# A change to a kernel

A Trainium2 kernel in Tile for eight cores. Each change is traced through the code before it is run; then its result is given, and at the end why.

## The inputs

From the reference program:

~~~python
kernel_name = 'mk_macaron_d1_jaxref_r4_137a34'
_drawn_inputs = setup_float32
def setup_float32(seed: int=0):
    np.random.seed(seed)
    _w = jnp.asarray
    def _L0_attn_setup():
        import jax, jax.numpy as jnp
        import numpy as np
        B, N, C = (4, 1370, 256)
        H, DH = (16, C // 16)
        N_ROPE = 1369
        def _rotate_half(x):
            x1, x2 = jnp.split(x, 2, axis=-1)
            return jnp.concatenate([-x2, x1], axis=-1)
        def _rope_apply(x, sin, cos):
            return x * cos + _rotate_half(x) * sin
        key = jax.random.key(0)
        ks = jax.random.split(key, 7)
        return {'x': jax.random.normal(ks[0], (B, N, C), dtype=jnp.float32), 'sin': jax.random.normal(ks[1], (N_ROPE, DH), dtype=jnp.float32), 'cos': jax.random.normal(ks[2], (N_ROPE, DH), dtype=jnp.float32), 'w_qkv': jax.random.normal(ks[3], (C, 3 * C), dtype=jnp.float32) * C ** (-0.5), 'b_qkv': jax.random.normal(ks[4], (3 * C,), dtype=jnp.float32) * 0.02, 'w_proj': jax.random.normal(ks[5], (C, C), dtype=jnp.float32) * C ** (-0.5), 'b_proj': jax.random.normal(ks[6], (C,), dtype=jnp.float32) * 0.02}
    _L0_attn_in = _L0_attn_setup()
    def _L0_ffn_setup():
        import jax, jax.numpy as jnp
        import numpy as np
        B, T, D, F_FF, E, TOP_K = (8, 512, 256, 1024, 8, 2)
        CAP_FACTOR = 1.25
        key = jax.random.key(0)
        ks = jax.random.split(key, 7)
        s = 0.02
        return {'x': jax.random.normal(ks[0], (B, T, D), dtype=jnp.float32), 'w_router': jax.random.normal(ks[1], (D, E), dtype=jnp.float32) * s, 'b_router': jnp.zeros((E,), dtype=jnp.float32), 'w1': jax.random.normal(ks[2], (E, D, F_FF), dtype=jnp.float32) * s, 'b1': jnp.zeros((E, F_FF), dtype=jnp.float32), 'w2': jax.random.normal(ks[3], (E, F_FF, D), dtype=jnp.float32) * s, 'b2': jnp.zeros((E, D), dtype=jnp.float32)}
    _L0_ffn_in = _L0_ffn_setup()
    _d = {'L0_attn_x': _L0_attn_in['x'], 'L0_attn_sin': _L0_attn_in['sin'], 'L0_attn_cos': _L0_attn_in['cos'], 'L0_attn_w_qkv': _L0_attn_in['w_qkv'], 'L0_attn_b_qkv': _L0_attn_in['b_qkv'], 'L0_attn_w_proj': _L0_attn_in['w_proj'], 'L0_attn_b_proj': _L0_attn_in['b_proj'], 'L0_ffn_w_router': _L0_ffn_in['w_router'], 'L0_ffn_b_router': _L0_ffn_in['b_router'], 'L0_ffn_w1': _L0_ffn_in['w1'], 'L0_ffn_b1': _L0_ffn_in['b1'], 'L0_ffn_w2': _L0_ffn_in['w2'], 'L0_ffn_b2': _L0_ffn_in['b2']}
    _x0 = _d['L0_attn_x']
    _d['L0_attn_x'] = jax.random.normal(jax.random.fold_in(jax.random.key(0), 1), (2, 2048, 256), dtype=_x0.dtype)
    del _x0
    return _d
def setup_float32(seed=0):
    import zlib
    import numpy as np
    out = dict(_drawn_inputs(seed))
    spreads = {'L0_ffn_b_router': (0.0, 0.1), 'L0_ffn_b1': (0.0, 0.318), 'L0_ffn_b2': (0.0, 0.1)}
    factors = {}
    for name, (base, spread) in spreads.items():
        noise = np.random.default_rng([zlib.crc32(name.encode()), seed]).standard_normal(out[name].shape)
        drawn = base * np.exp(spread * noise) if base else spread * noise
        out[name] = jnp.asarray(drawn.astype(out[name].dtype))
    for name, factor in factors.items():
        out[name] = (out[name] * factor).astype(out[name].dtype)
    return out
def setup_inputs():
    return {k: jnp.asarray(v).astype(jnp.bfloat16) for k, v in setup_float32(0).items()}
~~~

## The kernel

This version passes the check below. Parts that the changes do not touch are left out, as marked.

~~~python
import numpy as np
import ml_dtypes
import concourse.bass as bass
from concourse import mybir
from concourse.kernels.custom_comms.mesh import tile_mesh_allgather_device, tile_mesh_alltoall_device
from contextlib import nullcontext
from concourse.libnrt import PhysicalAddress, get_dma_mask_from_physical, logical_to_physical_core_id
BF = mybir.dt.bfloat16
F32 = mybir.dt.float32
U32 = mybir.dt.uint32
ALU = mybir.AluOpType
ACTF = mybir.ActivationFunctionType
AX = mybir.AxisListType
GROUPS = [list(range(8))]
CAP = 640
def input_shard_spec():
    return {}
NS = 112
SAFE = (75.0 * 4.0) ** 2
# ... lines 20 to 25 stand in the diff
    ustrict = (p[:, None] < p[None, :]).astype(np.float32)
    ones = np.ones((128, 128))
    perm = ((p[:, None] == p[None, :] + 16) & (p[None, :] % 32 < 16)).astype(np.float32)
    bsel = np.zeros((128, 8))
    for r in range(128):
        bsel[r, (r // 32) + (0 if r % 32 < 16 else 4)] = 1.0
    return np.concatenate([ident, ustrict, ones, perm, bsel], axis=1).astype(ml_dtypes.bfloat16)
def kernel(tc, ins, outs):
    nc = tc.nc
    x, out = ins["L0_attn_x"][:], outs[0][:]
    V, A, P, T, SP = nc.vector, nc.scalar, nc.gpsimd, nc.tensor, nc.sync
    pid = nc.sync.partition_id()
# ... lines 38 to 40 left out
    iota_d = nc.inline_tensor(np.repeat(np.arange(1.0, NS + 1), 8)[None, :].astype(ml_dtypes.bfloat16), name="ciota")
    pre_d = nc.inline_tensor(np.concatenate([np.ones((679, 16)), np.zeros((679, 16))], axis=1).astype(ml_dtypes.bfloat16), name="cpre")
    mk_d = nc.inline_tensor((np.arange(8)[None, :] < np.arange(8)[:, None]).astype(ml_dtypes.bfloat16), name="mkc")
    with (
        tc.sbuf_pool(name="w", bufs=1) as wp,
        tc.sbuf_pool(name="sb", bufs=1) as sb,
        tc.sbuf_pool(name="rot", bufs=2) as rp,
# ... lines 48 to 51 left out
        tc.manual_schedule(engines={ENG_PE, mybir.EngineType.SP}),
    ):
        def ps_big(dtype=F32):
            return big.tile([128, 1024], dtype, name="psb", tag="big")
        def ps_acc():
            return accp.tile([128, 512], F32, name="psa", tag="acc")
        xb = sb.tile([128, 4, 256], BF, name="xb")
        xv = x.rearrange("b n d -> (b n) d").rearrange("(i p c) d -> c p i d", c=8, p=128)
        SP.dma_start(out=xb[:], in_=xv[bass.ds(pid, 1)].squeeze(0))
        wrb = wp.tile([128, 2, 8], BF, name="wrb")
        A.dma_start(out=wrb[:], in_=ins["L0_ffn_w_router"][:].rearrange("(k p) e -> p k e", p=128))
        cb = wp.tile([128, 520], BF, name="cb")
        A.dma_start(out=cb[:], in_=cb_d[:, :])
        ident, ustrict, ones, perm = (cb[:, k * 128:(k + 1) * 128] for k in range(4))
        bsel = cb[:, 512:520]
        identf = wp.tile([128, 128], F32, name="identf")
        P.tensor_copy(out=identf[:], in_=ident)
        brt = wp.tile([128, 8], BF, name="brt")
        A.dma_start(out=brt[:], in_=ins["L0_ffn_b_router"][:].partition_broadcast(128))
        io8 = wp.tile([128, 42], F32, name="io8")
        A.dma_start(out=io8[:], in_=sm_d[:, :])
# ... lines 73 to 75 left out
        SP.dma_start(out=maskc[:], in_=mk_d[bass.ds(pid, 1), :].squeeze(0).partition_broadcast(128))
        iotaE = wp.tile([128, NS, 8], BF, name="iotaE")
        SP.dma_start(out=iotaE[:].rearrange("p s e -> p (s e)"), in_=iota_d[0, :].partition_broadcast(128))
# ... lines 79 to 82 left out
        def load_expert(e, gate=None):
            d = SP.dma_start(out=w1t[e], in_=ins["L0_ffn_w1"][e].rearrange("(k p) f -> p k f", p=128))
            if gate is not None:
                tc.add_manual_dep(d.ins, gate.ins.name, mybir.DependencyInfo(mybir.DependencyClass.Sync, mybir.DependencyReason.DATA), reason="weights behind the choice exchange")
            SP.dma_start(out=w2t[e], in_=ins["L0_ffn_w2"][e].rearrange("(c p) d -> p c d", p=128))
        b1r = wp.tile([64, 128], BF, name="b1r")
        b2t = wp.tile([128, 8, 256], BF, name="b2t")
        wqkv = wp.tile([128, 2, 768], BF, name="wqkv")
        bqkv = wp.tile([1, 768], BF, name="bqkv")
        bpt = wp.tile([1, 256], BF, name="bpt")
        wpj = wp.tile([128, 4, 256], BF, name="wpj")
        csd = dp.tile([2048, 32], BF, name="csd")
# ... lines 95 to 101 stand in the diff
            SP.dma_start(out=csd[0:679, :], in_=pre_d[:, :])
            SP.dma_start(out=csd[679:2048, 0:16], in_=ins["L0_attn_cos"][:, :])
            SP.dma_start(out=csd[679:2048, 16:32], in_=ins["L0_attn_sin"][:, :])
        def late_loads(gate):
            for e in range(1, 8):
                load_expert(e, gate)
                gate = None
# ... lines 109 to 111 left out
            SP.dma_start(out=csn[:], in_=csv[bass.ds(pid, 1)].squeeze(0))
            SP.dma_start(out=bpt[:], in_=ins["L0_attn_b_proj"][:].unsqueeze(0))
            wpv = ins["L0_attn_w_proj"][:].rearrange("(g h d) c -> h d g c", g=4, h=4)
            for h in range(4):
                SP.dma_start(out=wpj[32 * h:32 * h + 16, :, :], in_=wpv[h])
        mhalf = wp.tile([128, 4], F32, name="mhalf")
        P.memset(mhalf[:], -0.5)
# ... lines 119 to 125 stand in the diff
            w = ps_big()
            for _ in range(n):
                T.matmul(w[:, 0:512], lhsT=src[:, 0:128], rhs=src[:, 0:512], start=True, stop=True)
        pcs0 = ps_acc()
        for k in range(2):
            T.matmul(pcs0[:, 0:8], lhsT=ones, rhs=wrb[:, k, :], start=(k == 0), stop=(k == 1))
        wc = wp.tile([128, 2, 8], F32, name="wc")
        V.scalar_tensor_tensor(out=wc[:], in0=pcs0[:, 0:8].unsqueeze(1).to_broadcast([128, 2, 8]), scalar=-1.0 / 256, in1=wrb[:], op0=ALU.mult, op1=ALU.add)
        wch = wp.tile([128, 2, 8], BF, name="wch")
        V.tensor_copy(out=wch[:], in_=wc[:])
        wcl = wp.tile([128, 2, 8], BF, name="wcl")
        V.tensor_tensor(out=wcl[:], in0=wc[:], in1=wch[:], op=ALU.subtract)
        def stats(src, i, mv):
            st = rp.tile([128, 6], F32, name="st", tag="st")
            V.bn_stats(out=st[:], in_=src[:, i, :])
            V.bn_aggr(out=mv[:, i, :], in_=st[:])
        def rstd(mv, rs, sl):
            n = len(range(*sl.indices(4)))
            V.tensor_scalar(out=rs[:, sl], in0=mv[:, sl, 1], scalar1=1e-5, scalar2=None, op0=ALU.add)
            P.tensor_tensor(out=rs[:, sl], in0=rs[:, sl], in1=mhalf[:, 0:n], op=ALU.pow)
        class St:
            pass
        def alloc_state(nm):
            s = St()
            for n_, sh, dt_ in (("mv", [128, 4, 2], F32), ("rs", [128, 4], F32), ("lg", [128, 4, 8], F32), ("mx", [128, 4, 8], F32), ("ix", [128, 4, 8], U32),
                                ("ixf", [128, 4, 2], F32), ("m0", [128, 4, 8], BF), ("m1", [128, 4, 8], BF), ("mm", [128, 4, 8], BF),
# ... lines 152 to 166 stand in the diff
                    for k in range(2):
                        T.transpose(out=pt[:, (j * 2 + k) * 128:(j * 2 + k + 1) * 128], in_=src[:, i, k * 128:(k + 1) * 128], identity=ident)
                for q, cp in enumerate(cps):
                    cp(out=xt[:, q * n * 128:(q + 1) * n * 128], in_=pt[:, q * n * 128:(q + 1) * n * 128])
            for i in tl:
# ... lines 172 to 185 stand in the diff
            V.tensor_tensor(out=lg[:, sl, :], in0=lg[:, sl, :], in1=brt[:].unsqueeze(1).to_broadcast(sh), op=ALU.add)
            for i in tl:
                V.max(out=mx[:, i, :], in_=lg[:, i, :])
            for i in tl:
                V.max_index(out=ix[:, i, :], in_max=mx[:, i, :], in_values=lg[:, i, :])
            V.tensor_copy(out=s.ixf[:, sl, :], in_=ix[:, sl, 0:2])
            V.tensor_tensor(out=s.m0[:, sl, :], in0=iota8[:, 0:n, :], in1=s.ixf[:, sl, 0:1].to_broadcast(sh), op=ALU.is_equal)
            V.tensor_tensor(out=s.m1[:, sl, :], in0=iota8[:, 0:n, :], in1=s.ixf[:, sl, 1:2].to_broadcast(sh), op=ALU.is_equal)
            s.last = V.tensor_tensor(out=s.mm[:, sl, :], in0=s.m0[:, sl, :], in1=s.m1[:, sl, :], op=ALU.add)
        def side(s, src, tl, gate=None):
            n = len(tl)
            sl = slice(tl[0], tl[-1] + 1, tl[1] - tl[0])
            sh = [128, n, 8]
            def after(ins, what):
                if what is not None:
                    tc.add_manual_dep(ins.ins, what.ins.name, mybir.DependencyInfo(mybir.DependencyClass.NoSync, mybir.DependencyReason.DATA), reason="behind the critical chain")
            after(V.tensor_tensor(out=s.gt[:, sl, :], in0=s.lg[:, sl, :], in1=s.mx[:, sl, 0:1].to_broadcast(sh), op=ALU.subtract), s.last)
            for q, i in enumerate(tl):
                after(V.tensor_scalar(out=s.xn[:, i, :], in0=src[:, i, :], scalar1=s.mv[:, i, 0:1], scalar2=s.rs[:, i:i + 1], op0=ALU.subtract, op1=ALU.mult), s.last if q < 2 else gate)
            s.exp = A.activation(out=s.gt[:, sl, :], in_=s.gt[:, sl, :], func=ACTF.Exp)
            after(V.tensor_reduce(out=s.gs[:, sl], in_=s.gt[:, sl, :], axis=AX.X, op=ALU.add), gate)
            V.reciprocal(out=s.gs[:, sl], in_=s.gs[:, sl])
            V.tensor_tensor(out=s.gt[:, sl, :], in0=s.gt[:, sl, :], in1=s.gs[:, sl].unsqueeze(2).to_broadcast(sh), op=ALU.mult)
# ... lines 209 to 216 left out
        def experts(xn, wb, fin, cnt, slow, hooks={}):
# ... lines 218 to 230 left out
            ST = sb.tile([128, 4, 8, 128], BF, name="ST", tag="ST")
            def st_build(i):
                pst = accp.tile([128, 1024], BF, name="psst", tag="acc")
                for e in range(8):
                    T.transpose(out=pst[:, e * 128:(e + 1) * 128], in_=Sw[:, i, :, e], identity=ident)
                if i % 2 == 0:
                    V.tensor_copy(out=ST[:NS, i], in_=pst[:NS].rearrange("p (e t) -> p e t", e=8))
                else:
                    A.copy(out=ST[:NS, i], in_=pst[:NS].rearrange("p (e t) -> p e t", e=8))
            hsb, gl = {}, {}
            def w1_stage(e):
                h = ps_big()
                hv = h[:].rearrange("p (c s) -> p c s", s=128)
                hsb[e] = rp.tile([128, 8, NS], F32, name="hsb", tag="hsb")
                gl[e] = rp.tile([128, 8, NS], BF, name="gl", tag="gl")
                for c in range(8):
                    for k in range(2):
                        T.matmul(hv[:, c, 0:NS], lhsT=w1t[e][:, k, c * 128:(c + 1) * 128], rhs=bufT[k][(0, 0, 1, 1, 2, 2, 2, 2)[e]][:, (0, 1, 0, 1, 0, 1, 2, 3)[e], :], start=(k == 0), stop=(k == 1))
                for q in range(2):
                    V.tensor_tensor(out=hsb[e][:, 4 * q:4 * q + 4, :], in0=hv[:, 4 * q:4 * q + 4, 0:NS], in1=b1c[:, e * 8 + 4 * q:e * 8 + 4 * q + 4].unsqueeze(2).to_broadcast([128, 4, NS]), op=ALU.add)
                    last_gelu[0] = A.activation(out=gl[e][:, 4 * q:4 * q + 4, :], in_=hsb[e][:, 4 * q:4 * q + 4, :], func=ACTF.Gelu)
            w1_stage(0)
            w1_stage(1)
            st_build(0)
            st_build(1)
            y = []
            obs = {}
            def w2_stage(e):
# ... lines 259 to 269 stand in the diff
                if e == 1:
                    st_build(2)
                    st_build(3)
                if e in hooks:
# ... lines 274 to 286 stand in the diff
            kw_ = rp.tile([128, 4], BF, name="kw", tag="kw")
            V.tensor_copy(out=kw_[:], in_=wb[:, :, bass.ds(e, 1)].squeeze(2))
            w1s = SS[:, 1024:3072].rearrange("p (k f) -> p k f", k=2)
            V.tensor_copy(out=w1s, in_=w1all[:, bass.ds(e, 1)].squeeze(1))
            w2s = SS[:, 3072:5120].rearrange("p (c f) -> p c f", c=8)
            V.tensor_copy(out=w2s, in_=w2all[:, bass.ds(e, 1)].squeeze(1))
            b1s = sb.tile([128, 8], F32, name="b1s", tag="b1s")
            V.tensor_copy(out=b1s[:], in_=b1c[:].rearrange("p (e c) -> p e c", c=8)[:, bass.ds(e, 1)].squeeze(1))
            b2s = SS[:, 6912:7168]
            V.tensor_copy(out=b2s, in_=b2t[:, bass.ds(e, 1)].squeeze(1))
            Se = SS[:, 0:1024].rearrange("p (w i s) -> p w i s", w=2, i=4)
            V.memset(Se, 0.0)
            V.tensor_tensor(out=Se[:, 0, :, 0:NS], in0=iotaE[:, :, 0].unsqueeze(1).to_broadcast([128, 4, NS]), in1=ks[:].unsqueeze(2).to_broadcast([128, 4, NS]), op=ALU.is_equal)
            V.tensor_tensor(out=Se[:, 1, :, 0:NS], in0=Se[:, 0, :, 0:NS], in1=kw_[:].unsqueeze(2).to_broadcast([128, 4, NS]), op=ALU.mult)
# ... lines 301 to 303 left out
            be = SS[:, 6656:6912].rearrange("p (k s) -> p k s", k=2)
# ... lines 305 to 307 left out
            STe = SS[:, 6144:6656].rearrange("p (i t) -> p i t", i=4)
# ... lines 309 to 313 left out
            ge = SS[:, 5120:6144].rearrange("p (c s) -> p c s", c=8)
            for c in range(8):
                A.activation(out=ge[:, c, :], in_=hv[:, c, :], func=ACTF.Gelu, bias=b1s[:, c:c + 1])
            for c in range(8):
                T.matmul(pm[:, 0:256], lhsT=ge[:, c, :], rhs=w2s[:, c, :], start=(c == 0), stop=(c == 7))
            oe = rp.tile([128, 256], BF, name="oe", tag="oe")
            V.tensor_tensor(out=oe[:], in0=pm[:, 0:256], in1=b2s, op=ALU.add)
            for i in range(4):
                T.matmul(pm[:, i * 256:(i + 1) * 256], lhsT=STe[:, i, :], rhs=oe[:], start=True, stop=True)
            V.tensor_tensor(out=acc[:], in0=acc[:], in1=pm[:].rearrange("p (i d) -> p i d", i=4), op=ALU.add)
        def ffn(s, src, acc, fin, nm, last_tl, warm_src, after_recv=None, mid=lambda: None, wrap=nullcontext, finish=None, **kw):
            mm, gt, gs, xn = s.mm, s.gt, s.gs, s.xn
            mall = sb.tile([128, 8, 32], BF, name="mall", tag="mall")
            tile_mesh_allgather_device(tc, mall[:], mm[:].rearrange("p i e -> p (i e)"), "R p f -> S p R f", replica_groups=GROUPS)
            rhs2 = sb.tile([128, 4, 16], BF, name="rhs2", tag="rhs2")
            V.tensor_copy(out=rhs2[:, :, 8:16], in_=mm[:])
            warm(11, warm_src)
            with nc.allow_low_precision(reason="small integer counts, exact in bf16"):
                gate = V.tensor_reduce(out=rhs2[:, :, 0:8], in_=mall[:].rearrange("p c (i e) -> p i e c", e=8), axis=AX.X, op=ALU.add)
            side(s, src, last_tl, gate)
# ... lines 334 to 340 stand in the diff
            r2 = rhs2[:].rearrange("p i e -> p (i e)")
            T.matmul(pp[:, 0:64], lhsT=ustrict, rhs=r2, start=True, stop=False, skip_group_check=True)
            T.matmul(pp[:, 16:64], lhsT=ones, rhs=r2[:, 0:48], start=False, stop=False, skip_group_check=True)
            T.matmul(pp[:, 32:64], lhsT=ones, rhs=r2[:, 0:32], start=False, stop=False, skip_group_check=True)
            T.matmul(pp[:, 48:64], lhsT=ones, rhs=r2[:, 0:16], start=False, stop=False, skip_group_check=True)
            ppv = pp[:, 0:64].rearrange("p (i e) -> p i e", e=16)
            for c in range(8):
                T.matmul(ppv[:, :, 0:8], lhsT=ident, rhs=mym[:, c, :].rearrange("p (i e) -> p i e", e=8), start=False, stop=(c == 7), skip_group_check=True)
            kp = sb.tile([128, 4, 8], BF, name="kp", tag="kp")
            V.scalar_tensor_tensor(out=kp[:], in0=ppv[:, :, 0:8], scalar=CAP - 0.5, in1=mm[:], op0=ALU.is_lt, op1=ALU.mult)
            warm(3, warm_src)
            pcnt = ps_acc()
            for i in range(4):
                T.matmul(pcnt[:, 0:8], lhsT=ones, rhs=kp[:, i, :], start=(i == 0), stop=(i == 3))
            warm(2, warm_src)
            key = sb.tile([128, 4, 8], BF, name="key", tag="key")
            V.scalar_tensor_tensor(out=key[:], in0=ppv[:, :, 8:16], scalar=1.0, in1=kp[:], op0=ALU.add, op1=ALU.mult)
            keyf = sb.tile([128, 4, 8], F32, name="keyf", tag="keyf")
            build_s(key)
            V.scalar_tensor_tensor(out=keyf[:], in0=ppv[:, :, 8:16], scalar=1.0, in1=kp[:], op0=ALU.add, op1=ALU.mult)
            W = sb.tile([128, 4, 8], F32, name="W", tag="W")
            V.tensor_tensor(out=W[:], in0=gt[:], in1=kp[:], op=ALU.mult)
            V.tensor_reduce(out=gs[:], in_=W[:], axis=AX.X, op=ALU.add)
            V.tensor_scalar(out=gs[:], in0=gs[:], scalar1=1e-6, scalar2=None, op0=ALU.max)
            V.reciprocal(out=gs[:], in_=gs[:])
            wb = sb.tile([128, 4, 8], BF, name="wb", tag="wb")
            V.scalar_tensor_tensor(out=wb[:], in0=W[:], scalar=0.5, in1=gs[:].unsqueeze(2).to_broadcast([128, 4, 8]), op0=ALU.mult, op1=ALU.mult)
            def slow():
                with tc.If(ovf[0] > NS):
                    pm = ps_big()
                    with tc.For_i(0, 4):
                        V.tensor_scalar(out=keyf[:], in0=keyf[:], scalar1=float(-NS), scalar2=None, op0=ALU.add)
                        with tc.For_i(0, 8) as e:
                            one_expert(e, xn, keyf, wb, acc, pm)
                    P.memset(Sw[:, :, NS:128, :], 0.0)
            with wrap() as cc:
                experts(xn, wb, fin, pcnt[0:1, 0:8], slow, hooks={7: mid}, **kw)
                if finish:
                    finish(cc)
        last_gelu = [None]
        sa = alloc_state("a")
        x1 = sb.tile([128, 4, 256], F32, name="x1")
        xta = front_a(sa, xb, [0, 1, 2, 3], False, (A.copy, A.copy))
        front_b(sa, [0, 1, 2, 3], xta, False)
        b1c = wp.tile([128, 64], F32, name="b1c")
# ... lines 386 to 391 stand in the diff
        bqr = wp.tile([1, 4, 128], BF, name="bqr")
        csr = wp.tile([128, 2, 2, 8, 16], BF, name="csr")
        bcol = wp.tile([128, 8], F32, name="bcol")
        cst = wp.tile([128, 2, 256], BF, name="cst")
        def regroup(dst, dstr, src):
            for g in range(4):
                s = src.rearrange("p (q g h d) -> p g h q d", q=2, g=4, h=4)[:, g]
                d = dst[:, g].rearrange("p (h q d) -> p h q d", h=4, q=2)
# ... lines 400 to 403 left out
        def qkv_prep_pool(gate):
            late_loads(gate)
            A.copy(out=x1[:], in_=xb[:])
# ... lines 407 to 409 left out
            P.tensor_copy(out=csr[:], in_=csn[:].rearrange("p u (s d) -> p u s d", s=2).unsqueeze(3).to_broadcast([128, 2, 2, 8, 16]))
        def qkv_prep_pe():
            pbias = ps_big()
            for g in range(4):
                T.matmul(pbias[:, g:g + 1], lhsT=bqk[0:1, g, :], rhs=ones[0:1, 0:1], start=True, stop=True)
                T.matmul(pbias[:, 4 + g:5 + g], lhsT=bqr[0:1, g, :], rhs=ones[0:1, 0:1], start=True, stop=True)
# ... lines 416 to 418 left out
            A.copy(out=bcol[:], in_=pbias[:, 0:8])
            A.copy(out=cst[:], in_=pbias[:, 512:1024].rearrange("p (s j) -> p s j", s=2))
        mv1 = sb.tile([128, 4, 2], F32, name="mv1")
        rs1 = sb.tile([128, 4], F32, name="rs1")
        xn1 = sb.tile([128, 4, 256], BF, name="xn1", tag="hi")
        xnT = sb.tile([128, 2, 2, 256], BF, name="xnT", tag="lo")
        snd, rcv, kz, v1 = [], [], [], []
        for u in range(2):
            snd.append(sb.tile([128, 8, 192], BF, name=f"snd{u}"))
# ... lines 428 to 461 stand in the diff
                for k in range(2):
                    T.transpose(out=ptb[:, k * 256 + b * 128:k * 256 + (b + 1) * 128], in_=xn1[:, 2 * b + u, k * 128:(k + 1) * 128], identity=ident)
            (V.tensor_copy if u else A.copy)(out=xnT[:, u], in_=ptb[:, 0:512].rearrange("p (k t) -> p k t", k=2))
        def send_pair(u):
            tile_mesh_alltoall_device(tc, rcv[u][:], snd[u][:], replica_groups=GROUPS)
            P.tensor_copy(out=v1[u][:, :, :, 0:16], in_=rcv[u][:, :, 128:192].rearrange("p r (a d) -> p r a d", d=16))
        def v_part(u, b, hold={}):
            if b == 0:
                hold[u] = ps_acc()
            pv = hold[u]
            T.matmul(pv[:, b * 256:(b + 1) * 256], lhsT=ones[0:1, :], rhs=bqkv[0:1, 512:768], start=(b == 0), stop=False, skip_group_check=True)
            for k in range(2):
                T.matmul(pv[:, b * 256:(b + 1) * 256], lhsT=xnT[:, u, k, b * 128:(b + 1) * 128], rhs=wqkv[:, k, 512:768], start=False, stop=(k == 1), skip_group_check=True)
            if b == 1:
                (V.tensor_copy if u else A.copy)(out=snd[u][:].rearrange("p (b g) f -> p b g f", b=2)[:, :, :, 128:192], in_=pv[:].rearrange("p (b g d) -> p b g d", b=2, g=4))
        def qk_part(u, g):
            pq = ps_acc()
            for w_, o_ in ((wqk, 0), (wqr, 256)):
                for k in range(2):
                    T.matmul(pq[:, o_:o_ + 256], lhsT=w_[:, k, g, :], rhs=xnT[:, u, k, :], start=(k == 0), stop=(k == 1))
            qa = rp.tile([128, 2, 128], BF, name="qa1", tag="qa1")
            qr = rp.tile([128, 2, 128], BF, name="qr1", tag="qr1")
            for q, d_ in ((0, qa), (1, qr)):
                V.scalar_tensor_tensor(out=d_[:], in0=pq[:, q * 256:(q + 1) * 256].rearrange("p (b j) -> p b j", b=2), scalar=bcol[:, 4 * q + g:4 * q + g + 1], in1=cst[:, q:q + 1, u * 128:(u + 1) * 128].to_broadcast([128, 2, 128]), op0=ALU.add, op1=ALU.mult)
            P.tensor_tensor(out=snd[u][:].rearrange("p (b g) f -> p g b f", b=2)[:, g, :, 0:128], in0=qa[:], in1=qr[:], op=ALU.add)
        def qkv_pair(u):
            sv = snd[u][:].rearrange("p (b g) f -> p g b f", b=2)
            cv = [cst[:, w:w + 1, u * 128:(u + 1) * 128] for w in range(2)]
            for gp in range(2):
                pqa = ps_big()
                pqr = ps_big() if gp else [ps_acc(), ps_acc()]
                for gg in range(2):
# ... lines 494 to 496 left out
                    for w_, d_ in ((wqk, da), (wqr, dr)):
                        for k in range(2):
                            T.matmul(d_, lhsT=w_[:, k, g, :], rhs=xnT[:, u, k, :], start=(k == 0), stop=(k == 1))
                qa = rp.tile([128, 2, 2, 128], BF, name="qa", tag="qa")
                qr = rp.tile([128, 2, 2, 128], BF, name="qr", tag="qr")
                for gg in range(2):
                    g = gp * 2 + gg
                    dr = pqr[:, gg * 512:gg * 512 + 256] if gp else pqr[gg][:, 0:256]
                    A.activation(out=qa[:, gg], in_=pqa[:, gg * 512:gg * 512 + 256].rearrange("p (b j) -> p b j", b=2), func=ACTF.Identity, bias=bcol[:, g:g + 1])
                    V.scalar_tensor_tensor(out=qr[:, gg], in0=dr.rearrange("p (b j) -> p b j", b=2), scalar=bcol[:, 4 + g:5 + g], in1=cv[1].to_broadcast([128, 2, 128]), op0=ALU.add, op1=ALU.mult)
                V.tensor_tensor(out=qa[:].rearrange("p g b j -> p (g b) j"), in0=qa[:].rearrange("p g b j -> p (g b) j"), in1=cv[0].to_broadcast([128, 4, 128]), op=ALU.mult)
                V.tensor_tensor(out=sv[:, gp * 2:gp * 2 + 2, :, 0:128], in0=qa[:], in1=qr[:], op=ALU.add)
            for b in range(2):
                v_part(u, b)
            send_pair(u)
        def kz_part(u, a, b, cp, alloc=ps_acc):
            pk = alloc()
            n = (b - a) * 128
            T.matmul(pk[:, 0:n], lhsT=perm, rhs=rcv[u][:, a:b, 0:128], start=True, stop=True)
            cp(out=kz[u][:, a:b, :], in_=pk[:, 0:n].rearrange("p (r j) -> p r j", j=128))
# ... lines 517 to 523 stand in the diff
        tr_pair(1)
        qk_part(1, 0)
# ... lines 526 to 533 stand in the diff
        oaccs = {}
        oqs = [sb.tile([128, 16, 32], BF, name=f"oq{q}") for q in range(2)]
        for q in range(2):
            P.memset(oqs[q][:], 0.0)
        def qk_mm(scs, kcol, q):
            for h in range(4):
                T.matmul(scs[h // 2][:, (h % 2) * 512:(h % 2 + 1) * 512], lhsT=kcol[32 * h:32 * h + 32, :], rhs=q[32 * h:32 * h + 32], start=True, stop=True)
        def queries(qb):
            return rcv[qb // 2][:, :, (qb % 2) * 64:(qb % 2 + 1) * 64]
        def qk_stage(qb, kt):
            scs = [ps_big(), ps_big()]
            qk_mm(scs, kz[kt // 8][:, kt % 8, :], queries(qb))
            return scs
        def exp_stage(scs):
            pes = []
            for pr in range(2):
                pe = ppool.tile([128, 1024], BF, name="pe", tag="pe")
                A.activation(out=pe[:], in_=scs[pr][:], func=ACTF.Exp, scale=0.25)
                pes.append(pe)
            return pes
        sq = SS[:, 0:2048].rearrange("p (u r j) -> p u r j", u=2, r=8)
        nm = sb.tile([8, 5], F32, name="nm")
        def norm_chunk(c):
            pn = ps_acc()
# ... lines 558 to 571 left out
        def true_max(pes_last):
            pm, pa = ps_big(), ps_acc()
# ... lines 574 to 625 left out
        def pv_stage(qb, kt, pes):
# ... lines 627 to 629 left out
            for h in range(4):
                T.matmul(oaccs[qb][32 * h:32 * h + 32, :], lhsT=v1[u][:, r, h, :], rhs=pes[h // 2][:, (h % 2) * 512:(h % 2 + 1) * 512],
                         start=(kt == 0), stop=(kt == 15), skip_group_check=True)
        def normalise(qb):
            os_ = rp.tile([128, 16, 32], F32, name="os", tag="os")
            V.transpose(out=os_[:].rearrange("p a b -> p (a b)"), in_=oaccs[qb][:])
            rd = rp.tile([128, 16], F32, name="rd", tag="rd")
            V.reciprocal(out=rd[:], in_=os_[:, :, 16])
            oq = oqs[qb % 2]
            V.tensor_tensor(out=oq[:, :, 0:16], in0=os_[:, :, 0:16], in1=rd[:].unsqueeze(2).to_broadcast([128, 16, 16]), op=ALU.mult)
            on = rp.tile([128, 8, 64], BF, name="on", tag="on")
            V.transpose(out=on[:].rearrange("p r j -> p (r j)"), in_=oq[:].rearrange("p a b -> p (a b)"))
            tile_mesh_alltoall_device(tc, ro[:, :, qb * 64:(qb + 1) * 64], on[:], replica_groups=GROUPS)
        def proj_parts(u):
            parts = []
            for b in range(2):
                i, hold = 2 * b + u, {}
                def first(b=b, hold=hold):
                    hold["pj"] = ps_acc()
                    T.matmul(hold["pj"][:, 0:256], lhsT=ones[0:1, :], rhs=bpt[:], start=True, stop=False)
                def one(g, b=b, i=i, hold=hold):
                    T.matmul(hold["pj"][:, 0:256], lhsT=ro[:, b * 4 + g, u * 128:(u + 1) * 128], rhs=wpj[:, g, :], start=False, stop=(g == 3))
                    if g == 3:
                        V.tensor_tensor(out=x2[:, i, :], in0=x1[:, i, :], in1=hold["pj"][:, 0:256], op=ALU.add)
                parts += [first] + [lambda g=g, one=one: one(g) for g in range(4)]
# ... lines 655 to 675 stand in the diff
                pv_stage(*prev)
                if prev[1] == 15:
# ... lines 678 to 703 stand in the diff
        xtd = front_a(sc_, x2, [1, 3], True, (A.copy, A.copy))
        front_b(sc_, [1, 3], xtd, True)
        oall = [sb.tile([128, 8, 256], BF, name=f"oall{i}", tag=("oall0", "oall1", "ro", "v1all")[i]) for i in range(4)]
        ov = out.rearrange("b n d -> (b n) d").rearrange("(i p c) d -> i p c d", c=8, p=128)
        order = (0, 2, 1, 3)
        lands = [oall[i][:, 1:8, :] for i in order]
        def send_out(cc):
            for arm in tc.SwitchCoreId([mybir.EngineType.Pool, mybir.EngineType.SP, mybir.EngineType.Activation], n=128):
# ... lines 712 to 725 stand in the diff
~~~

## The check

Each version is built for the chip and then run in the instruction-level simulator with its race detector on. The run must end, and the outputs must be finite and agree with the reference within bounds. A version can fail by a data race, a semaphore race, a deadlock, NaN or inf, wrong values, a read of memory that it has not written, or a refusal by the build. The simulator fills memory that was never written with NaN and refuses most reads of bytes that still belong to an earlier tile. Tile gives a tile its slot at its first write; tiles of one tag take their slots in the order in which the code first writes them, while other ready work may be reordered; a deadlock over slots is found when the kernel is built.

## Change 1, to the kernel above

~~~diff
--- before.py
+++ after.py
@@ -20,6 +20,9 @@
 ENG_PE = mybir.EngineType.PE
 def phys(logical):
     return PhysicalAddress.from_phys(logical_to_physical_core_id(logical))
+def mask_bits(src, dst):
+    mask = get_dma_mask_from_physical(src, dst)
+    return [b for b in range(16) if mask >> b & 1]
 def _consts():
     p = np.arange(128)
     ident = np.eye(128)
@@ -95,7 +98,9 @@
         csn = wp.tile([128, 2, 32], BF, name="csn")
         SP.dma_start(out=b1r[:], in_=ins["L0_ffn_b1"][:].rearrange("e (c f) -> (e c) f", c=8))
         load_expert(0)
-        SP.dma_start(out=b2t[:].rearrange("p e d -> p (e d)"), in_=ins["L0_ffn_b2"][:].rearrange("e d -> (e d)").partition_broadcast(128))
+        SS = sb.tile([128, 8192], BF, name="SS")
+        b2r = SS[0:1, 0:2048]
+        SP.dma_start(out=b2r, in_=ins["L0_ffn_b2"][:].rearrange("e d -> (e d)").unsqueeze(0))
         def qkv_loads():
             SP.dma_start(out=wqkv[:], in_=ins["L0_attn_w_qkv"][:].rearrange("(k p) f -> p k f", p=128))
             SP.dma_start(out=bqkv[:], in_=ins["L0_attn_b_qkv"][:].unsqueeze(0))
@@ -119,7 +124,6 @@
         P.memset(wpj[:], 0.0)
         v1all = sb.tile([128, 2, 8, 4, 32], BF, name="v1all", tag="v1all")
         P.memset(v1all[:], 1.0)
-        SS = sb.tile([128, 8192], BF, name="SS")
         S, Sw = (SS[:, o_:o_ + 4096].rearrange("p (i s e) -> p i s e", i=4, e=8) for o_ in (0, 4096))
         P.memset(Sw[:, :, NS:128, :], 0.0)
         def warm(n, src):
@@ -152,15 +156,23 @@
                                 ("gt", [128, 4, 8], F32), ("gs", [128, 4], F32), ("xn", [128, 4, 256], BF), ("lo", [128, 4, 256], BF), ("hi", [128, 4, 256], BF)):
                 setattr(s, n_, sb.tile(sh, dt_, name=n_ + nm, tag=n_))
             return s
+        def wide_parts(src, tl, xt, cps):
+            parts = []
+            for j, i in enumerate(tl):
+                def one(k, j=j, i=i, hold={}):
+                    if k == 0:
+                        hold[j] = ps_acc()
+                    T.transpose(out=hold[j][:, k * 128:(k + 1) * 128], in_=src[:, i, k * 128:(k + 1) * 128], identity=identf[:])
+                    if k == 1:
+                        cps[j](out=xt[:, j * 256:(j + 1) * 256], in_=hold[j][:, 0:256])
+                parts += [lambda one=one: one(0), lambda one=one: one(1)]
+            return parts
         def front_a(s, src, tl, wide, cps):
             n = len(tl)
             xt = sb.tile([128, n * 256], F32 if wide else BF, name="xt", tag=f"xt{n}")
             if wide:
-                for j, i in enumerate(tl):
-                    pt = ps_acc()
-                    for k in range(2):
-                        T.transpose(out=pt[:, k * 128:(k + 1) * 128], in_=src[:, i, k * 128:(k + 1) * 128], identity=identf[:])
-                    cps[j](out=xt[:, j * 256:(j + 1) * 256], in_=pt[:, 0:256])
+                for f_ in wide_parts(src, tl, xt, cps):
+                    f_()
             else:
                 pt = ps_big(BF)
                 for j, i in enumerate(tl):
@@ -172,14 +184,19 @@
                 stats(src, i, s.mv)
             rstd(s.mv, s.rs, slice(tl[0], tl[-1] + 1, tl[1] - tl[0]))
             return xt
-        def front_b(s, tl, xt, wide):
+        def logit_parts(n, xt, ws, pl):
+            seq = [(w_, k) for w_ in ws for k in range(2)]
+            def one(j, q):
+                w_, k = seq[q]
+                T.matmul(pl[:, j * 8:(j + 1) * 8], lhsT=xt[:, (j * 2 + k) * 128:(j * 2 + k + 1) * 128], rhs=w_[:, k, :], start=(q == 0), stop=(q == len(seq) - 1))
+            return [lambda j=j, q=q: one(j, q) for j in range(n) for q in range(len(seq))]
+        def front_b(s, tl, xt, wide, pl=None):
             n = len(tl)
             sl = slice(tl[0], tl[-1] + 1, tl[1] - tl[0])
-            pl = ps_acc()
-            seq = [(w_, k) for w_ in ((wc,) if wide else (wch, wcl)) for k in range(2)]
-            for j in range(n):
-                for q, (w_, k) in enumerate(seq):
-                    T.matmul(pl[:, j * 8:(j + 1) * 8], lhsT=xt[:, (j * 2 + k) * 128:(j * 2 + k + 1) * 128], rhs=w_[:, k, :], start=(q == 0), stop=(q == len(seq) - 1))
+            if pl is None:
+                pl = ps_acc()
+                for f_ in logit_parts(n, xt, (wc,) if wide else (wch, wcl), pl):
+                    f_()
             lg, mx, ix = s.lg, s.mx, s.ix
             sh = [128, n, 8]
             V.tensor_tensor(out=lg[:, sl, :], in0=pl[:, 0:8 * n].rearrange("p (i e) -> p i e", e=8), in1=s.rs[:, sl].unsqueeze(2).to_broadcast(sh), op=ALU.mult)
@@ -259,11 +276,11 @@
                 o = ps_big()
                 for c in range(8):
                     T.matmul(o[:NS, 0:256], lhsT=gl[e][:, c, :], rhs=w2t[e][:, c, :], start=(c == 0), stop=(c == 7))
-                obs[e] = rp.tile([128, 256], BF, name="ob", tag="ob")
+                obs[e] = snd[e // 6][:].rearrange("p r f -> p (r f)")[:, (e % 6) * 256:(e % 6 + 1) * 256]
                 V.tensor_tensor(out=obs[e][:NS], in0=o[:NS, 0:256], in1=b2t[:NS, e, :], op=ALU.add)
-            def comb(e):
-                for i in (0, 2, 1, 3):
-                    T.matmul(y[i % 2][:, (i // 2) * 256:(i // 2) * 256 + 256], lhsT=ST[:NS, i, e, :], rhs=obs[e][:NS], start=(e == 0 and i < 2), stop=(e == 7), skip_group_check=True)
+            def comb(e, hf):
+                for b in range(2):
+                    T.matmul(y[hf][:, b * 256:(b + 1) * 256], lhsT=ST[:NS, 2 * b + hf, e, :], rhs=obs[e][:NS], start=(e == 0 and b == 0), stop=(e == 7), skip_group_check=True)
             for e in range(8):
                 if e >= 1 and e + 1 < 8:
                     w1_stage(e + 1)
@@ -274,13 +291,19 @@
                     hooks[e]()
                 w2_stage(e)
                 if e == 1:
-                    y += [ps_acc(), ps_acc()]
+                    y.append(ps_acc())
                 if e:
-                    comb(e - 1)
+                    comb(e - 1, 0)
                 if e == 3:
                     slow()
-            comb(7)
-            fin(y)
+            y.append(ps_acc())
+            comb(0, 1)
+            comb(1, 1)
+            comb(7, 0)
+            fin(0, y[0])
+            for e in range(2, 8):
+                comb(e, 1)
+            fin(1, y[1])
         def one_expert(e, xn, keyf, wb, acc, pm):
             ks = rp.tile([128, 4], BF, name="ks", tag="ks")
             V.tensor_copy(out=ks[:], in_=keyf[:, :, bass.ds(e, 1)].squeeze(2))
@@ -334,7 +357,7 @@
             gl_ = A.preload_act_table(ACTF.Gelu)
             tc.add_manual_dep(gl_.ins, s.exp.ins.name, mybir.DependencyInfo(mybir.DependencyClass.NoSync, mybir.DependencyReason.DATA), reason="table switch after the gate exponentials")
             if after_recv:
-                after_recv(gate)
+                after_recv(s.last)
             mym = sb.tile([128, 8, 32], BF, name="mym", tag="mym")
             P.tensor_tensor(out=mym[:], in0=mall[:], in1=maskc[:].unsqueeze(2).to_broadcast([128, 8, 32]), op=ALU.mult)
             pp = ps_acc()
@@ -386,6 +409,13 @@
         pb1 = ps_big(BF)
         T.transpose(out=pb1[:, 0:64], in_=b1r[:], identity=ident[0:64, 0:64])
         V.tensor_copy(out=b1c[:], in_=pb1[:, 0:64])
+        b2f = b2t[:].rearrange("p e d -> p (e d)")
+        for q in range(2):
+            pb2 = ps_big()
+            for hf in range(2):
+                o_ = q * 1024 + hf * 512
+                T.matmul(pb2[:, hf * 512:(hf + 1) * 512], lhsT=ones[0:1, :], rhs=b2r[0:1, o_:o_ + 512], start=True, stop=True)
+            A.copy(out=b2f[:, q * 1024:(q + 1) * 1024], in_=pb2[:])
         wqk = wp.tile([128, 2, 4, 128], BF, name="wqk")
         wqr = wp.tile([128, 2, 4, 128], BF, name="wqr")
         bqk = wp.tile([1, 4, 128], BF, name="bqk")
@@ -428,34 +458,22 @@
             rcv.append(sb.tile([128, 8, 192], BF, name=f"rcv{u}"))
             kz.append(sb.tile([128, 8, 128], BF, name=f"kz{u}"))
             v1.append(v1all[:, u])
-        def fin_a(y):
-            def add(i):
-                V.tensor_tensor(out=x1[:, i, :], in0=x1[:, i, :], in1=y[i % 2][:, (i // 2) * 256:(i // 2) * 256 + 256], op=ALU.add)
-            def bn(i):
-                st = rp.tile([128, 6], F32, name="st", tag=f"st{i}")
-                V.bn_stats(out=st[:], in_=x1[:, i, :])
-                return st
-            def agg(u, sts):
+        def fin_a(u, y):
+            with tc.manual_schedule(engines={mybir.EngineType.DVE}):
+                sts = []
+                for i in (u, u + 2):
+                    V.tensor_tensor(out=x1[:, i, :], in0=x1[:, i, :], in1=y[:, (i // 2) * 256:(i // 2) * 256 + 256], op=ALU.add)
+                for i in (u, u + 2):
+                    sts.append(rp.tile([128, 6], F32, name="st", tag=f"st{i}"))
+                    V.bn_stats(out=sts[-1][:], in_=x1[:, i, :])
                 for i, st in zip((u, u + 2), sts):
                     V.bn_aggr(out=mv1[:, i, :], in_=st[:])
                 rstd(mv1, rs1, slice(u, 4, 2))
-            def norm(u):
                 for i in (u, u + 2):
                     V.tensor_scalar(out=xn1[:, i, :], in0=x1[:, i, :], scalar1=mv1[:, i, 0:1], scalar2=rs1[:, i:i + 1], op0=ALU.subtract, op1=ALU.mult)
-            with tc.manual_schedule(engines={mybir.EngineType.DVE}):
-                add(0)
-                add(2)
-                s0 = [bn(0), bn(2)]
-                agg(0, s0)
-                add(1)
-                add(3)
-                norm(0)
-                s1 = [bn(1), bn(3)]
-                agg(1, s1)
-                norm(1)
-        def fin_c(y):
-            for i in (0, 2, 1, 3):
-                V.tensor_tensor(out=oall[i][:, 0, :], in0=x2[:, i, :], in1=y[i % 2][:, (i // 2) * 256:(i // 2) * 256 + 256], op=ALU.add)
+        def fin_c(u, y):
+            for i in (u, u + 2):
+                V.tensor_tensor(out=oall[i][:, 0, :], in0=x2[:, i, :], in1=y[:, (i // 2) * 256:(i // 2) * 256 + 256], op=ALU.add)
         def tr_pair(u):
             ptb = ps_big(BF)
             for b in range(2):
@@ -517,7 +535,7 @@
         ffn(sa, xb, x1, fin_a, "a", [0, 1, 2, 3], xta, after_recv=qkv_prep_pool, mid=qkv_prep_pe)
         pl_ = A.preload_act_table_set("exp_and_others")
         tc.add_manual_dep(pl_.ins, last_gelu[0].ins.name, mybir.DependencyInfo(mybir.DependencyClass.Sync, mybir.DependencyReason.DATA), reason="table switch after the last gelu")
-        warm(10, xta)
+        warm(6, xta)
         tr_pair(0)
         warm(2, xta)
         qkv_pair(0)
@@ -526,8 +544,6 @@
         qk_part(1, 1)
         with tc.high_priority(offset=200):
             kz_part(0, 0, 2, A.copy, ps_big)
-            kz_part(0, 2, 5, V.tensor_copy, ps_big)
-            kz_part(0, 5, 8, V.tensor_copy)
         ro = sb.tile([128, 8, 256], BF, name="ro", tag="ro")
         x2 = sb.tile([128, 4, 256], F32, name="x2")
         sc_ = alloc_state("c")
@@ -655,21 +671,32 @@
             return parts
         steps = [(qb, kt) for qb in range(4) for kt in range(16)]
         fill = []
+        def nop():
+            pass
         def spare():
             if fill:
                 fill.pop(0)()
         def sq_part(u):
             P.tensor_tensor(out=sq[:, u], in0=rcv[u][:, :, 0:128], in1=rcv[u][:, :, 0:128], op=ALU.mult)
-        def early_front():
-            front_b(sc_, [0, 2], xtc[0], True)
+        def early_stats():
+            for i in (0, 2):
+                stats(x2, i, sc_.mv)
+            rstd(sc_.mv, sc_.rs, slice(0, 3, 2))
+        early = {}
+        def early_alloc():
+            early["pl"] = ps_acc()
+            early["parts"] = logit_parts(2, early["xt"], (wc,), early["pl"])
+        def early_choice():
+            front_b(sc_, [0, 2], early["xt"], True, early["pl"])
             side(sc_, x2, [0, 2])
-        xtc = []
         prev = None
         for (qb, kt) in steps:
             if (qb, kt) == (1, 0):
                 with tc.If(safe == 0):
                     true_max(prev[2])
             scs = qk_stage(qb, kt)
+            if (qb, kt) == (0, 0):
+                kz_part(0, 2, 5, V.tensor_copy)
             pes = exp_stage(scs)
             spare()
             if prev is not None:
@@ -678,26 +705,29 @@
                     normalise(prev[0])
             spare()
             if (qb, kt) == (0, 0):
-                fill += [lambda: qk_part(1, 2), lambda: None, lambda: qk_part(1, 3), lambda: None, lambda: v_part(1, 0), lambda: v_part(1, 1), lambda: send_pair(1)]
+                fill += [lambda: kz_part(0, 5, 8, V.tensor_copy), lambda: qk_part(1, 2), nop, lambda: qk_part(1, 3), nop, lambda: v_part(1, 0), nop, lambda: v_part(1, 1), lambda: send_pair(1)]
             if (qb, kt) == (0, 4):
-                fill += [lambda: kz_part(1, 0, 3, V.tensor_copy), lambda: None, lambda: kz_part(1, 3, 5, V.tensor_copy), lambda: None, lambda: kz_part(1, 5, 8, V.tensor_copy)]
+                fill += [lambda: kz_part(1, 0, 3, V.tensor_copy), lambda: sq_part(1), lambda: kz_part(1, 3, 5, V.tensor_copy), nop, lambda: kz_part(1, 5, 8, V.tensor_copy)]
                 sq_part(0)
-                sq_part(1)
             if qb == 0 and 8 <= kt < 12:
                 norm_chunk(kt - 8)
             if (qb, kt) == (0, 13):
                 safe = norm_flag()
             if (qb, kt) == (2, 7):
                 pr = proj_parts(0)
-                fill += pr[:5] + [lambda: None, lambda: None] + pr[5:]
-            if (qb, kt) == (2, 14):
-                xtc.append(front_a(sc_, x2, [0, 2], True, (V.tensor_copy, V.tensor_copy)))
-            if (qb, kt) == (3, 2):
-                early_front()
+                fill += pr[:5] + [nop, nop] + pr[5:]
+            if (qb, kt) == (2, 13):
+                early["xt"] = sb.tile([128, 512], F32, name="xt", tag="xt2")
+                early_stats()
+                wpt = wide_parts(x2, [0, 2], early["xt"], (V.tensor_copy, V.tensor_copy))
+                fill += [wpt[0], wpt[1], nop, nop, wpt[2], wpt[3]]
+            if (qb, kt) == (3, 3):
+                early_alloc()
+                fill += [f for q_ in early["parts"] for f in (q_, nop)] + [early_choice]
             prev = (qb, kt, pes)
         pv_stage(*prev)
         normalise(3)
-        warm(7, xta)
+        warm(10, xta)
         for f_ in proj_parts(1):
             f_()
         warm(3, xta)
@@ -712,14 +742,18 @@
                 rank = arm.logical % 8
                 root = phys(arm.logical - rank)
                 if rank:
+                    bits = mask_bits(arm.pa.phys, root.phys)
                     for q, i in enumerate(order):
-                        cc.remote_dma(oall[i][:, rank, :], oall[i][:, 0, :], remote_sem=cc.sems[q + 4 * (rank // 4)], pid=root.pnc, routing_id=root.rid, dma_engine_mask=get_dma_mask_from_physical(arm.pa.phys, root.phys))
+                        cc.remote_dma(oall[i][:, rank, :], oall[i][:, 0, :], remote_sem=cc.sems[q + 4 * (rank // 4)], pid=root.pnc, routing_id=root.rid, dma_engine_mask=sum(1 << b for b in bits[q::4]))
                 else:
                     cc.wait_entry_barrier(synchronizes=lands)
+                    for q, i in enumerate(order):
+                        (SP if q % 2 == 0 else A).dma_start(out=ov[i][:, 0:1, :], in_=oall[i][:, 0:1, :])
                     for hf in range(2):
-                        got = sum(get_dma_mask_from_physical(phys(arm.logical + r).phys, root.phys).bit_count() for r in range(max(1, 4 * hf), 4 * hf + 4))
                         for q, i in enumerate(order):
-                            cc.wait_inc(cc.sems[q + 4 * hf], got, acquire=[oall[i][:, max(1, 4 * hf):4 * hf + 4, :]])
-                            (SP if q % 2 == 0 else A).dma_start(out=ov[i][:, 4 * hf:4 * hf + 4, :], in_=oall[i][:, 4 * hf:4 * hf + 4, :])
+                            lo, hi = max(1, 4 * hf), 4 * hf + 4
+                            got = sum(len(mask_bits(phys(arm.logical + r).phys, root.phys)[q::4]) for r in range(lo, hi))
+                            cc.wait_inc(cc.sems[q + 4 * hf], got, acquire=[oall[i][:, lo:hi, :]])
+                            (SP if q % 2 == 0 else A).dma_start(out=ov[i][:, lo:hi, :], in_=oall[i][:, lo:hi, :])
         ffn(sc_, x2, x2, fin_c, "c", [1, 3], xta, finish=send_out,
             wrap=lambda: tc.collective(replica_groups=GROUPS, shared_outs=lands, sems=8))
~~~

### Trace

1. Hunks in order.
 - `mask_bits`: lists the set bits of a DMA mask.
 - b2 load: goes to `SS[0:1, 0:2048]`, with `SS` allocated earlier.
 - `wide_parts`, `logit_parts`, `front_b(..., pl=None)`: fp32 transposes and router matmuls become callables; tags `acc`, `xt2`.
 - `w2_stage`/`comb`: `obs` moves into `snd`; `y` becomes one half at a time.
 - `after_recv(s.last)`: different gate for the weight loads.
 - b2 broadcast by K=1 matmuls into `ps_big`.
 - `fin_a`/`fin_c`: called per half.
 - `warm` counts and `kz_part` placement.
 - Attention fill queue: new order, `early_*`.
 - `send_out`: split masks, separate store of row 0.

2. b2. Does anything touch `SS` columns 0:2048 between the load and its readers? `S` is columns 0:4096 and `Sw` is 4096:8192; the early memset touches `Sw` only. `build_s` runs inside `ffn`, after the broadcast matmuls in program order, so Tile sees the matmul read and orders the later write behind it. The matmuls: lhsT `ones[0:1, :]`, rhs 512 columns, each output one 2 KiB bank (hf 0 and hf 1 of a 4 KiB `pb2`). q=0 fills `b2f` 0:1024 and q=1 fills 1024:2048, so all eight rows of `b2t` are written on 128 partitions before `w2_stage` reads `b2t[:NS, e, :]`. A bf16 value times 1.0 in fp32 comes back exact.

3. `wide_parts`. Does the mutable default `hold={}` leak between tiles? The `def` executes on each j, giving a fresh dict each time, and `one=one` binds the right function. k=0 allocates and writes columns 0:128; k=1 writes 128:256 and then copies `[:, 0:256]`. Both halves exist by the copy.

4. `logit_parts`. For n=2, ws=(wc,), seq has 2 entries: 4 matmuls in order (0,0),(0,1),(1,0),(1,1). j=0 has stopped before j=1's start clears the bank's bits. The Trainium skill's PSUM page says a starting matmul clears bits, not data, so columns 0:8 survive.

5. `obs` in `snd`. `snd[u]` holds 8*192 = 1536 columns = 6*256. e=0 uses snd0 0:256, e=5 uses snd0 1280:1536, e=6 and 7 use snd1 0:512. No overlap. Only `[:NS]` is written and only `[:NS]` is read. `snd` is filled before the first `ffn` call, so the name exists. In layer a, `qkv_pair(0)` later writes `snd[0]`; the combs that read it are tracked accesses of that same tile. In layer c the writer meets an earlier exchange source. Is reuse of an exchange source ordered? The passing code rotates `on`, an exchange source, through tag "on" of the two-slot pool over four query blocks, which needs exactly that ordering; the helper's source read is therefore an access Tile orders.

6. `comb`. y[0] gets e=0 at loop trip e=1, e=6 at trip 7, then comb(7,0). y[1] gets 0, 1, then 2..7. In each, the sole start is (e=0, b=0); b=1 finds its bits cleared and overwrites columns 256:512. Output i=2b+hf sits at column b*256, and `fin_a` reads `(i // 2) * 256` for i=u, u+2: u gives 0, u+2 gives 256. Match. All eight `obs` now persist, so late comb(e,1) reads no rotated buffer. `fin(0, y[0])` reads one bank while TensorE writes y[1], another tile and therefore another bank.

7. `acc` slots there. y[0] is first written after `st_build(3)`; y[1] after the loop. `qkv_prep_pe` takes `ps_big`. At most two y are held, as before, for a shorter time. The bank count of `accp` stands on unprinted lines, but the old `y += [ps_acc(), ps_acc()]`, whose two tiles `comb` wrote in turn, shows at least two.

8. `fin_a`. Per half: add two tiles, stats, aggregate, `rstd` over slice(u,4,2), normalise two tiles. Same operations; the slice gives 2 elements. `slow()` at e==3 still changes `acc` before either fin.

9. Gate. `s.last` is set in `front_b`, before `ffn`. The DMA now waits on an earlier DVE instruction, so no cycle arises; the weights merely start sooner.

10. Queue at qb 0. kz(0,2,5) comes after `qk_stage(0,0)` and is needed at kt=2. Fill of 9: (0,1) kz58, qk2; (0,2) nop, qk3; (0,3) nop, v0; (0,4) nop, v1; `send_pair` is left over. At (0,4) five are appended: (0,5) send, kz(1,0..3); (0,6) sq_part(1), kz(1,3..5); (0,7) nop, kz(1,5..8). kz[0][5] is needed at (0,5), kz[1][0] at (0,8), `sq[:,1]` at the earliest by norm_chunk at (0,8). All are written before, in program order. v0's accumulator is held across pv_stage, beside at most one `oaccs` tile: two slots suffice.

11. Queue at qb 2 and 3. 12 items pop over (2,8)..(2,13); the last writes x2[2] in the second spare of (2,13), ahead of `early_stats`. wpt: (2,14) two, (2,15) nops, (3,0) two. At (3,0) the hold is opened before pv_stage(2,15) and closed after normalise(2); it stands beside `oaccs[2]` only. `oaccs[3]` first appears at (3,1), after both have their reader issued. `early_alloc` at (3,3) holds `pl` beside `oaccs[3]`; 9 items pop by the first spare of (3,8), and `early_choice` closes `pl`. Its `rs` came from `early_stats`, slice(0,3,2), length 2. `xt2` is next allocated by `xtd`, after the last logits matmul in PE order. No slot cycle even if `oaccs` shares a two-slot `acc`.

12. `send_out`. Do increments equal the waits? Sender q uses `bits[q::4]`; the root sums `len(mask_bits(...)[q::4])` over r=1..3 or 4..7 with the same src/dst pair, on sems[q+4*hf]. The count per set bit is the convention of the earlier `bit_count` sum. With 16 bits, each slice has 4: hf=0 expects 12, hf=1 16. Could a slice be empty? Only if a mask has under 4 bits; the lines do not print masks, and the Trainium skill does not say their widths. Row 0 is stored from local `oall[i][:, 0:1, :]`, written by `fin_c` (tracked), while lo:hi stores follow their acquire. Rows 0, 1:4 and 4:8 cover the output exactly once.

13. Space: the rotating `ob` tag goes and no tile is added; growth is nil.

14. No fault follows from the printed lines. The riskiest new accesses are `obs` over `snd` in layer c, closed by Tile's tracking as shown by the rotating `on`, and the split masks, closed by the matching `[q::4]` on both sides provided masks have four bits. The forecast is a pass.

Verdict before the run: it passes the check (chance of passing: 82 in 100).

### Result

The version passed the check.

## Why change 1 passed

A near version read memory that it had not written, or went out of bounds:

~~~text
concourse.bass_interp.WorkerFailure: Worker process crashed during simulation: 1 (exit code 1), 2 (exit code 1), 3 (exit code 1), 4 (exit code 1), 5 (exit code 1), 6 (exit code 1), 7 (exit code 1), 8 (exit code 1)
Worker 1 raised RuntimeError: Attempt to read data for sbuf tensor rcv1_263 (id: 63) accessed memory that's uninitialized
(The other workers' errors are in this exception's `raised`, and on stderr.)
~~~

From that version to this one:

~~~diff
--- before.py
+++ after.py
@@ -708,7 +708,6 @@
                 fill += [lambda: kz_part(0, 5, 8, V.tensor_copy), lambda: qk_part(1, 2), nop, lambda: qk_part(1, 3), nop, lambda: v_part(1, 0), nop, lambda: v_part(1, 1), lambda: send_pair(1)]
             if (qb, kt) == (0, 4):
-                fill += [lambda: kz_part(1, 0, 3, V.tensor_copy), nop, lambda: kz_part(1, 3, 5, V.tensor_copy), nop, lambda: kz_part(1, 5, 8, V.tensor_copy)]
+                fill += [lambda: kz_part(1, 0, 3, V.tensor_copy), lambda: sq_part(1), lambda: kz_part(1, 3, 5, V.tensor_copy), nop, lambda: kz_part(1, 5, 8, V.tensor_copy)]
                 sq_part(0)
-                sq_part(1)
             if qb == 0 and 8 <= kt < 12:
                 norm_chunk(kt - 8)
~~~

The easiest place to break was the fill queue of the attention loop. Rule: Tile traces a read against the writes issued before it in program order, so `sq_part(1)` must be called after `send_pair(1)`, which writes `rcv[1]`.

The queue of `(0, 0)` grew from seven entries to nine. Two `spare()` calls per step pop eight entries over steps `(0, 1)` to `(0, 4)`. So `send_pair(1)` remains and runs at the first `spare()` of `(0, 5)`. The new entry `lambda: sq_part(1)` follows it in the same list and runs at the first `spare()` of `(0, 6)`, before `norm_chunk(0)` at `(0, 8)`.

The near version called `sq_part(1)` directly at the end of `(0, 4)`, one step before the exchange. Its message, uninitialised `rcv1_263`, fits that read; `sq_part` reads `rcv[u][:, :, 0:128]`. In the kernel before the change the direct call was safe: with seven entries, `send_pair(1)` was popped at the first `spare()` of `(0, 4)`, ahead of the call.

`kz_part(1, ...)` also sits behind `send_pair(1)`. Its first piece runs in `(0, 5)` and the last in `(0, 7)`, and `qk_stage` first uses `kz[1]` at `(0, 8)`.

The trace in hindsight. The forecast was right. Step 10 decided it: its recount places `send_pair(1)` first in `(0, 5)` and `sq_part(1)` in `(0, 6)`, which is what separates this version from the near one. Step 14, however, named other accesses as the riskiest and did not mention this order. Two are loose. Step 13 says that no tile is added and passes over the two `pb2` tiles, which use the existing slots of tag "big". Step 11 dates the hold of `pl` from `early_alloc` at `(3, 3)`, though its slot is taken at its first write, the first logits matmul in `(3, 4)`.

Step 5 rested on an inference about exchange sources from the rotating `on`. Steps 7 and 11 leaned on the unprinted bank count of `accp`, step 10 on the body of `norm_chunk`, and step 12 on mask widths that are not printed. The pass settles these doubts for the checker: the build found no slot cycle, no race was reported on `snd`, and the split masks met their counts. No chip run is shown.

To carry over. When entries are added to a queue that a loop drains at a fixed rate, recount the step at which each producer is popped, and check that every consumer called directly in the loop still comes after it.
